# A change to a kernel

A Trainium2 kernel in Tile for eight cores. Each change is traced through the code before it is run; then its result is given, and at the end why.

## The inputs

From the reference program:

~~~python
kernel_name = 'mk_prb_d1_jaxref_r8_355042'
~~~

The reference program's inputs, by name, type and shape, before any split over the cores:

~~~text
L0_attn_hidden_states: bfloat16 [4, 256, 256]
L0_attn_w_qkvz: bfloat16 [8192, 256]
L0_attn_w_ba: bfloat16 [64, 256]
L0_attn_conv_w: bfloat16 [6144, 1, 4]
L0_attn_A_log: bfloat16 [32]
L0_attn_dt_bias: bfloat16 [32]
L0_attn_norm_weight: bfloat16 [64]
L0_attn_w_out: bfloat16 [256, 2048]
L0_ffn_SU_ug: bfloat16 [256]
L0_ffn_SU_dp: bfloat16 [1024]
L0_ffn_Wscale_ug: bfloat16 [2048]
L0_ffn_Wscale_dp: bfloat16 [256]
L0_ffn_W_up: bfloat16 [1024, 256]
L0_ffn_W_gate: bfloat16 [1024, 256]
L0_ffn_W_down: bfloat16 [256, 1024]
~~~

## The kernel

This version passes the check below.

~~~python
import numpy as np
import ml_dtypes
import concourse.bass as bass
from concourse import mybir
BF = mybir.dt.bfloat16
F32 = mybir.dt.float32
I16 = mybir.dt.int16
AF = mybir.ActivationFunctionType
ALU = mybir.AluOpType
AX8 = ("core_a", "core_b", "hbm")
def input_shard_spec():
    return {
        "L0_attn_w_qkvz": (AX8, None),
        "L0_attn_w_ba": (AX8, None),
        "L0_attn_A_log": (AX8,),
        "L0_attn_dt_bias": (AX8,),
        "L0_attn_w_out": (None, AX8),
        "L0_ffn_W_up": (AX8, None),
        "L0_ffn_W_gate": (AX8, None),
        "L0_ffn_SU_dp": (AX8,),
    }
def _hadamard(n):
    h = np.ones((1, 1))
    while h.shape[0] < n:
        h = np.block([[h, h], [h, -h]])
    return h
def _consts():
    bf = ml_dtypes.bfloat16
    p = np.arange(128)
    s = np.arange(8)
    r32 = p % 32
    ident = np.eye(128)
    id8c = (p[:, None] % 8 == s[None, :]) * 1.0
    m7 = np.tile((s == 7) * 1.0, (128, 1))
    ex = np.repeat((r32[:, None] // 8 == np.arange(4)[None, :]) * 1.0, 8, 1)
    up = ex * np.tile((s[None, :] > p[:, None] % 8) * -1.0, (1, 4))
    lv8 = np.repeat((r32[:, None] // 8 == 2 * np.arange(2)[None, :]) * 1.0, 8, 1)
    lv16 = np.tile(((r32 < 16) * 1.0)[:, None], (1, 16))
    blk2 = np.kron(np.eye(2), np.ones((64, 1)))
    id32 = np.tile(np.eye(32), (4, 1))
    small = np.concatenate([id8c, m7, ex, up, lv8, lv16, id32, blk2, np.zeros((128, 6))], 1)
    blk64 = np.kron(np.eye(2), np.ones((64, 64))) / 64.0
    triu = (p[:, None] <= p[None, :]) * 1.0
    c1 = np.concatenate([ident, small, triu], 1).astype(bf)
    causal = np.where(p[:, None] <= p[None, :], 0.0, -30000.0)
    rsel = np.stack([(p[:, None] == 8 * (p[None, :] // 8) + i) * 1.0 for i in range(1, 7)], 1).reshape(128, -1)
    c2 = np.concatenate([np.tile(causal, (1, 4)), rsel, _hadamard(128), blk64, ident / 8.0], 1).astype(bf)
    selg = np.zeros((64, 8, 128))
    selc = np.zeros((64, 2, 4, 128))
    sel2 = np.zeros((64, 2, 128))
    for u in range(8):
        for k in range(3):
            selg[k * 8 + u, u, :] = 1.0
            selc[32 + k * 8 + u, u // 4, u % 4, :] = 1.0
    for pr in range(2):
        for hh in range(2):
            for k in range(3):
                sel2[k * 8 + 4 + pr * 2 + hh, pr, hh * 64 : hh * 64 + 64] = 1.0
    cs = np.concatenate([selg.reshape(64, -1), selc.reshape(64, -1), sel2.reshape(64, -1)], 1).astype(bf)
    h8 = _hadamard(8).astype(np.float32)
    return c1, c2, cs, h8
def kernel(tc, ins, outs):
    nc = tc.nc
    c1_np, c2_np, cs_np, h8_np = _consts()
    d_c1 = nc.inline_tensor(c1_np, "c_one")
    d_c2 = nc.inline_tensor(c2_np, "c_two")
    d_cs = nc.inline_tensor(cs_np, "c_sel")
    d_h8 = nc.inline_tensor(h8_np, "c_h8")
    V, S, G, T, SY = nc.vector, nc.scalar, nc.gpsimd, nc.tensor, nc.sync
    x_d = ins["L0_attn_hidden_states"]
    with (
        nc.allow_low_precision(reason="bf16 operands, fp32 accumulation"),
        tc.sbuf_pool(name="cst", bufs=1) as cst,
        tc.sbuf_pool(name="wk", bufs=2) as wk,
        tc.sbuf_pool(name="w8", bufs=6) as w8,
        tc.psum_pool(name="psf", bufs=2) as ppf,
        tc.psum_pool(name="ps0", bufs=3) as pp0,
        tc.psum_pool(name="ps1", bufs=3) as pp1,
    ):
        def ps(name, shape=(128, 512), dt=F32, hf=None):
            pool = ppf if hf is None else (pp0, pp1)[hf]
            return pool.tile(list(shape), dt, name=name, tag="ps")
        def sb(name, shape, dt=BF):
            return cst.tile(list(shape), dt, name=name)
        xt = sb("xt", [128, 8, 256])
        xv = x_d[:].rearrange("a s h -> (a s) h").rearrange("(n p) h -> p n h", p=128)
        c1 = sb("c1", c1_np.shape)
        for i in range(4):
            SY.dma_start(out=xt[:, 2 * i : 2 * i + 2, :], in_=xv[:, 2 * i : 2 * i + 2, :])
        SY.dma_start(out=c1[:], in_=d_c1[:])
        W = sb("W", [128, 2, 4, 256])
        wv = ins["L0_attn_w_qkvz"][:].rearrange("(pr hh t d) i -> hh d pr t i", pr=2, hh=2, t=4)
        for hh in range(2):
            for pr in range(2):
                SY.dma_start(out=W[64 * hh : 64 * hh + 64, pr], in_=wv[hh, :, pr])
        S.preload_act_table_set("natural_log_exp_and_others")
        ident = c1[:, 0:128]
        o = 128
        id8c, m7 = c1[:, o : o + 8], c1[:, o + 8 : o + 16]
        mex = c1[:, o + 16 : o + 48].rearrange("p (q s) -> p q s", q=4)
        mup = c1[:, o + 48 : o + 80].rearrange("p (q s) -> p q s", q=4)
        mlv = [c1[:, o + 80 : o + 96].bitcast(I16), c1[:, o + 96 : o + 112].bitcast(I16)]
        id32 = c1[:, o + 112 : o + 144]
        blk2 = c1[:, o + 144 : o + 146]
        triub = c1[:, o + 152 : o + 280]
        wba = sb("wba", [8, 256])
        SY.dma_start(out=wba[:], in_=ins["L0_attn_w_ba"][:])
        pid = SY.partition_id()
        cw = sb("cw", [128, 3, 2, 4])
        cwv = ins["L0_attn_conv_w"][:].rearrange("(ty n) o k -> ty n (o k)", ty=3)
        for ty in (1, 0, 2):
            SY.dma_start(
                out=cw[:, ty], in_=cwv[ty, bass.ds(pid * 256, 256), :].rearrange("(pr p) k -> p pr k", p=128)
            )
        adt = sb("adt", [128, 2, 4])
        SY.dma_start(out=adt[:, 0, :], in_=ins["L0_attn_A_log"][:].unsqueeze(0).broadcast_to([128, 4]))
        SY.dma_start(out=adt[:, 1, :], in_=ins["L0_attn_dt_bias"][:].unsqueeze(0).broadcast_to([128, 4]))
        cs = sb("cs", cs_np.shape[:0] + (64, cs_np.shape[1]))
        SY.dma_start(out=cs[:], in_=d_cs[:])
        selg = cs[:, 0:1024].rearrange("p (u n) -> p u n", u=8)
        selc = cs[:, 1024:2048].rearrange("p (c n) -> p c n", c=2)
        sel2 = cs[:, 2048:2304].rearrange("p (r n) -> p r n", r=2)
        c2 = sb("c2", c2_np.shape)
        SY.dma_start(out=c2[:], in_=d_c2[:])
        causal = c2[:, 0:512]
        rsel = c2[:, 512:1280].rearrange("p (i n) -> p i n", i=6)
        had, blk64, id8 = c2[:, 1280:1408], c2[:, 1408:1536], c2[:, 1536:1664]
        xo = sb("xo", [128, 256])
        SY.dma_start(out=xo[:], in_=x_d[:].rearrange("a s h -> (a s) h")[bass.ds(pid * 128, 128), :])
        wug = sb("wug", [128, 2, 256])
        SY.dma_start(out=wug[:, 0, :], in_=ins["L0_ffn_W_up"][:])
        SY.dma_start(out=wug[:, 1, :], in_=ins["L0_ffn_W_gate"][:])
        wdn = sb("wdn", [128, 2, 1024])
        SY.dma_start(out=wdn[:], in_=ins["L0_ffn_W_down"][:].rearrange("(t p) i -> p t i", p=128))
        wo = sb("wo", [128, 2, 256])
        SY.dma_start(out=wo[:], in_=ins["L0_attn_w_out"][:].rearrange("(t p) i -> p t i", p=128))
        nw = sb("nw", [128, 1])
        for hh in range(2):
            SY.dma_start(out=nw[64 * hh : 64 * hh + 64, :], in_=ins["L0_attn_norm_weight"][:].unsqueeze(1))
        su = sb("su", [128, 2])
        SY.dma_start(out=su[:], in_=ins["L0_ffn_SU_ug"][:].rearrange("(t p) -> p t", p=128))
        sud = sb("sud", [128, 1])
        SY.dma_start(out=sud[:], in_=ins["L0_ffn_SU_dp"][:].unsqueeze(1))
        wsd = sb("wsd", [128, 256])
        SY.dma_start(out=wsd[:], in_=ins["L0_ffn_Wscale_dp"][:].unsqueeze(0).broadcast_to([128, 256]))
        wsg = sb("wsg", [128, 2])
        wsv = ins["L0_ffn_Wscale_ug"][:].rearrange("(g n) -> g n", g=2)
        for g in range(2):
            SY.dma_start(out=wsg[:, g : g + 1], in_=wsv[g, bass.ds(pid * 128, 128)].unsqueeze(1))
        h8 = sb("h8", [128, 8], F32)
        SY.dma_start(out=h8[:], in_=d_h8[bass.ds(pid, 1), :].broadcast_to([128, 8]))
        eps_ln = sb("eps_ln", [128, 1], F32)
        V.memset(eps_ln[:], 1e-5)
        eps_k = sb("eps_k", [128, 1], F32)
        V.memset(eps_k[:], 1e-6)
        eps_o = sb("eps_o", [128, 1], F32)
        V.memset(eps_o[:], 64e-12)
        P = sb("P", [128, 3, 2, 4, 260])
        V.memset(P[:].rearrange("p t r b s -> p (t r b) s")[:, :, 0:3], 0.0)
        SPL = sb("SPL", [128, 4, 64])
        V.memset(SPL[:], 0.0)
        st = sb("st", [128, 8, 6], F32)
        mv = sb("mv", [128, 8, 2], F32)
        rstd = sb("rstd", [128, 8], F32)
        nmr = sb("nmr", [128, 8], F32)
        xn = sb("xn", [128, 8, 256])
        xnT = sb("xnT", [128, 2, 1024])
        def bn(n):
            V.bn_stats(st[:, n, :], xt[:, n, :])
        def ln_rstd(h):
            for n in range(4 * h, 4 * h + 4):
                V.bn_aggr(mv[:, n, :], st[:, n, :])
            sl = slice(4 * h, 4 * h + 4)
            S.activation(rstd[:, sl], mv[:, sl, 1], AF.Ln, bias=eps_ln[:])
            S.activation(rstd[:, sl], rstd[:, sl], AF.Exp, scale=-0.5)
        def ln_apply(h):
            sl = slice(4 * h, 4 * h + 4)
            V.scalar_tensor_tensor(nmr[:, sl], mv[:, sl, 0], -1.0, rstd[:, sl], op0=ALU.mult, op1=ALU.mult)
            for n in range(4 * h, 4 * h + 4):
                if n % 2 == 0:
                    S.activation(
                        xn[:, n, :], xt[:, n, :], AF.Identity, bias=nmr[:, n : n + 1], scale=rstd[:, n : n + 1]
                    )
                else:
                    V.tensor_scalar(
                        xn[:, n, :], xt[:, n, :], mv[:, n, 0:1], rstd[:, n : n + 1], op0=ALU.subtract, op1=ALU.mult
                    )
        def ln_tr(h):
            pt = ps("pt", (128, 2, 512), BF, hf=h)
            for n in (1, 0, 3, 2):
                for k in range(2):
                    T.transpose(
                        pt[:, k, 128 * n : 128 * n + 128], xn[:, 4 * h + n, 128 * k : 128 * k + 128], ident
                    )
            V.tensor_copy(xnT[:, :, 512 * h : 512 * h + 512], pt[:])
        for n in range(4):
            bn(n)
        ln_rstd(0)
        bn(4)
        bn(5)
        ln_apply(0)
        bn(6)
        bn(7)
        ln_rstd(1)
        WT = sb("WT", [128, 2, 8, 128])
        for k in range(2):
            pt = ps("pw", (128, 8, 128), BF, hf=k)
            for i in range(8):
                T.transpose(pt[:, i, :], W[:, i // 4, i % 4, 128 * k : 128 * k + 128], ident)
            if k == 0:
                S.copy(WT[:, k], pt[:])
            else:
                V.tensor_copy(WT[:, k], pt[:])
        ln_tr(0)
        def wt(k, pr, ty):
            return WT[:, k, pr * 4 + ty, :]
        dg = sb("dg", [128, 3, 2, 4, 128])
        def diag(ty, eng):
            for pr in range(2):
                for t in range(4):
                    eng.tensor_scalar(dg[:, ty, pr, t, :], ident, cw[:, ty, pr, t : t + 1], None, op0=ALU.mult)
        diag(1, V)
        ln_apply(1)
        ln_tr(1)
        triu = sb("triu", [128, 128], F32)
        G.tensor_copy(triu[:], triub)
        wbT = sb("wbT", [128, 2, 8])
        pt = ps("pb", (128, 2, 8), BF)
        for k in range(2):
            T.transpose(pt[:, k, :], wba[:, 128 * k : 128 * k + 128], c1[0:8, 0:8])
        V.tensor_copy(wbT[:], pt[:])
        diag(2, G)
        hb = []
        for hf in range(2):
            d = dict(
                E=sb(f"E{hf}", [128, 16, 128]),
                BA=sb(f"BA{hf}", [128, 16, 2, 128]),
                Bx=sb(f"Bx{hf}", [128, 16, 128]),
                N64=sb(f"N64{hf}", [128, 16, 64]),
                Y6=sb(f"Y6{hf}", [128, 16, 64]),
                Y7=sb(f"Y7{hf}", [128, 16, 128]),
                TF=sb(f"TF{hf}", [128, 16, 128]),
                S1=sb(f"S1{hf}", [128, 2, 2, 128]),
                R=sb(f"R{hf}", [128, 2, 2, 4, 128]),
            )
            hb.append(d)
        def preset(hf):
            d = hb[hf]
            G.memset(d["N64"][0:32, :, 32:64], 0.0)
            G.memset(d["S1"][:].rearrange("p b r n -> p (b r n)").bitcast(F32), 0.0)
            G.memset(d["Bx"][:].rearrange("p u n -> p (u n)").bitcast(F32), 0.0)
            G.tensor_copy(d["Y6"][:, :, 32:64], id32.unsqueeze(1).broadcast_to([128, 16, 32]))
            G.tensor_copy(
                d["Y7"][64:128, :, 64:128], ident[64:128, 64:128].unsqueeze(1).broadcast_to([64, 16, 64])
            )
        X = sb("X", [128, 2, 8, 4], F32)
        X2 = sb("X2", [128, 2, 8, 4], F32)
        A4 = sb("A4", [128, 4], F32)
        g = sb("g", [128, 8, 4], F32)
        Gc = sb("Gc", [128, 32], F32)
        sG = sb("sG", [128, 32], F32)
        eG = sb("eG", [128, 32], F32)
        Gs = sb("Gs", [128, 4, 8], F32)
        def split3(dst, src, eng):
            for k in range(3):
                eng.tensor_copy(dst[:, :, 8 * k : 8 * k + 8], src)
                if k < 2:
                    eng.tensor_tensor(src, src, dst[:, :, 8 * k : 8 * k + 8], op=ALU.subtract)
        def gates():
            pb = ps("pba", (128, 8, 8))
            for n in range(8):
                for k in range(2):
                    T.matmul(
                        pb[:, n, :], lhsT=xnT[:, k, 128 * n : 128 * n + 128], rhs=wbT[:, k, :], start=k == 0, stop=k == 1
                    )
            S.activation(A4[:], adt[:, 0, :], AF.Exp)
            yield
            pbv = pb[:].rearrange("p n (h two) -> p two n h", two=2)
            V.tensor_tensor(X[:, 0], pbv[:, 1], adt[:, 1, :].unsqueeze(1).broadcast_to([128, 8, 4]), op=ALU.add)
            V.tensor_scalar(X[:, 1], pbv[:, 0], -1.0, None, op0=ALU.mult)
            V.scalar_tensor_tensor(X2[:], X[:], -1.0, X[:], op0=ALU.mult, op1=ALU.min)
            S.activation(X2[:], X2[:], AF.Exp)
            S.activation(X2[:], X2[:], AF.Ln, bias=1.0)
            yield
            V.scalar_tensor_tensor(X[:], X[:], 0.0, X2[:], op0=ALU.max, op1=ALU.add)
            V.tensor_tensor(g[:], X[:, 0], A4[:].unsqueeze(1).broadcast_to([128, 8, 4]), op=ALU.mult)
            V.tensor_scalar(g[:], g[:], -1.0, -104.0, op0=ALU.mult, op1=ALU.max)
            pg = ps("pg", (128, 32))
            T.matmul(pg[:], lhsT=triu[:], rhs=g[:].rearrange("p a b -> p (a b)"), start=True, stop=True)
            yield
            V.tensor_copy(Gc[:], pg[:])
            S.activation(eG[:], pg[:], AF.Exp)
            V.tensor_tensor(sG[:], Gc[:], X[:, 1].rearrange("p a b -> p (a b)"), op=ALU.add)
            split3(SPL[:, :, 0:24], Gc[:].rearrange("p (b u) -> p b u", b=4), G)
            yield
        kq = sb("kq", [128, 2, 4, 2, 2, 128])
        ksq = sb("ksq", [128, 2, 4, 256])
        qsq = sb("qsq", [128, 2, 4, 256])
        rki = sb("rki", [128, 32], F32)
        lk = sb("lk", [128, 32], F32)
        set6a, set0, set6b, pre6b = [], [], [], []
        def proj(hf, ty):
            ts = slice(512 * hf, 512 * hf + 512)
            b2 = slice(2 * hf, 2 * hf + 2)
            for pr in range(2):
                pj = ps("pj", hf=None if ty == 2 else hf)
                for k in range(2):
                    T.matmul(pj[:], lhsT=wt(k, pr, ty), rhs=xnT[:, k, ts], start=k == 0, stop=k == 1)
                (S.copy if pr == 0 or ty != 1 else V.tensor_copy)(
                    P[:, ty, pr, b2, 3:259], pj[:].rearrange("p (b s) -> p b s", b=2)
                )
        def conv(hf, ty):
            b2 = slice(2 * hf, 2 * hf + 2)
            for pr in range(2):
                pc = ps("pc", (128, 2, 256), hf=hf)
                for t in range(4):
                    T.matmul(
                        pc[:], lhsT=dg[:, ty, pr, t, :], rhs=P[:, ty, pr, b2, t : t + 256], start=t == 0, stop=t == 3
                    )
                dst = kq[:, pr, b2, :, 1 - ty, :]
                (S.copy if pr == 0 else V.tensor_copy)(dst, pc[:].rearrange("p b (c s) -> p b c s", c=2))
                if ty == 1:
                    sq = ksq[:, pr, b2, :].rearrange("p b (c s) -> p b c s", c=2)
                    V.tensor_tensor(sq, dst, dst, op=ALU.mult)
                else:
                    S.activation(qsq[:, pr, b2, :], pc[:], AF.Square, scale=0.064)
        def knorm(hf):
            pk = ps("pk", (128, 2, 2, 2, 2), hf=hf)
            for b in range(2):
                for c in range(2):
                    for pr in range(2):
                        T.matmul(
                            pk[:, b, c, pr, :],
                            lhsT=ksq[:, pr, 2 * hf + b, 128 * c : 128 * c + 128],
                            rhs=blk2,
                            start=True,
                            stop=True,
                        )
            us = slice(16 * hf, 16 * hf + 16)
            set6a.append(S.activation(lk[:, us], pk[:].rearrange("p b c r h -> p (b c r h)"), AF.Ln, bias=eps_k[:]))
            S.activation(rki[:, us], lk[:, us], AF.Exp, scale=0.5)
            V.scalar_tensor_tensor(lk[:, us], lk[:, us], -1.0, sG[:, us], op0=ALU.mult, op1=ALU.subtract)
            split3(SPL[:, 2 * hf : 2 * hf + 2, 32:56], lk[:, us].rearrange("p (b u) -> p b u", b=2), V)
        WF = sb("WF", [128, 2, 2, 128])
        WD = sb("WD", [128, 256])
        WO = sb("WO", [128, 2, 256])
        wsgh = sb("wsgh", [128, 1], F32)
        wsp = sb("wsp", [128, 1], F32)
        def ffn_weights():
            wsum = sb("wsum", [128, 2, 2, 128])
            for g_ in range(2):
                G.tensor_tensor(wsum[:, g_, 0, :], wug[:, g_, 0:128], wug[:, g_, 128:256], op=ALU.add)
                G.tensor_tensor(wsum[:, g_, 1, :], wug[:, g_, 0:128], wug[:, g_, 128:256], op=ALU.subtract)
            sg8 = sb("sg8", [128, 8, 128])
            for q in range(8):
                G.tensor_scalar(sg8[:, q, :], ident, h8[:, q : q + 1], None, op0=ALU.mult)
            yield
            pt = ps("pf", (128, 4, 128), BF)
            for i in range(4):
                T.transpose(pt[:, i, :], wsum[:, i // 2, i % 2, :], ident)
            wsT = sb("wsT", [128, 4, 128])
            S.copy(wsT[:], pt[:])
            yield
            pf = ps("pf2", (128, 2, 2, 128))
            for i in range(4):
                T.matmul(pf[:, i // 2, i % 2, :], lhsT=had, rhs=wsT[:, i, :], start=True, stop=True)
            for hf in range(2):
                V.tensor_scalar(
                    WF[:, :, hf, :], pf[:, :, hf, :], su[:, hf : hf + 1], 1.0 / 16.0, op0=ALU.mult, op1=ALU.mult
                )
            G.tensor_scalar(wsgh[:], wsg[:, 1:2], 0.5, None, op0=ALU.mult)
            G.tensor_tensor(wsp[:], wsgh[:], wsg[:, 0:1], op=ALU.mult)
            yield
            pd = ps("pd", (128, 256))
            for o_ in range(2):
                for q in range(8):
                    T.matmul(
                        pd[:, 128 * o_ : 128 * o_ + 128],
                        lhsT=wdn[:, o_, 128 * q : 128 * q + 128],
                        rhs=sg8[:, q, :],
                        start=q == 0,
                        stop=q == 7,
                    )
            wdc = sb("wdc", [128, 256])
            S.copy(wdc[:], pd[:])
            yield
            pd2 = ps("pd2", (128, 256))
            T.matmul(pd2[:], lhsT=had, rhs=wdc[:], start=True, stop=True)
            sud32 = sb("sud32", [128, 1], F32)
            G.tensor_scalar(sud32[:], sud[:], 1.0 / 32.0, None, op0=ALU.mult)
            V.scalar_tensor_tensor(WD[:], pd2[:], sud32[:], wsd[:], op0=ALU.mult, op1=ALU.mult)
            yield
            pt = ps("po", (128, 2, 2, 128), BF)
            for o_ in range(2):
                for k in range(2):
                    T.transpose(pt[:, k, o_, :], wo[:, o_, 128 * k : 128 * k + 128], ident)
            nw2 = sb("nw2", [128, 1], F32)
            G.tensor_scalar(nw2[:], nw[:], 0.5, None, op0=ALU.mult)
            S.activation(WO[:], pt[:].rearrange("p k o n -> p k (o n)"), AF.Copy, scale=nw2[:])
            yield
        th = sb("th", [128, 2, 1024])
        hT = sb("hT", [128, 1024])
        def zgate(hf):
            ts = slice(512 * hf, 512 * hf + 512)
            for pr in range(2):
                pz = ps("pz")
                for k in range(2):
                    T.matmul(pz[:], lhsT=wt(k, pr, 3), rhs=xnT[:, k, ts], start=k == 0, stop=k == 1)
                set0.append(S.activation(th[:, pr, ts], pz[:], AF.Tanh, scale=0.5))
                V.tensor_scalar(th[:, pr, ts], th[:, pr, ts], 1.0, None, op0=ALU.add)
                yield
        def ffn(hf):
            ts = slice(512 * hf, 512 * hf + 512)
            pgt = ps("pgt")
            for k in range(2):
                T.matmul(pgt[:], lhsT=WF[:, 1, k, :], rhs=xnT[:, k, ts], start=k == 0, stop=k == 1)
            tg = wk.tile([128, 512], BF, name="tg")
            set0.append(S.activation(tg[:], pgt[:], AF.Tanh, scale=wsgh[:]))
            tg2 = wk.tile([128, 512], BF, name="tg2", tag="pmb")
            V.scalar_tensor_tensor(tg2[:], tg[:], 1.0, pgt[:], op0=ALU.add, op1=ALU.mult)
            yield
            pu = ps("pu")
            for k in range(2):
                T.matmul(pu[:], lhsT=WF[:, 0, k, :], rhs=xnT[:, k, ts], start=k == 0, stop=k == 1)
            V.scalar_tensor_tensor(hT[:, ts], pu[:], wsp[:], tg2[:], op0=ALU.mult, op1=ALU.mult)
            if hf == 1:
                pre6b.append(S.preload_act_table_set("natural_log_exp_and_others"))
            yield
        Q4 = [slice(32 * q, 32 * q + 32) for q in range(4)]
        BD8 = sb("BD8", [128, 32, 8])
        RTs = [None, None]
        qes = [None, None]
        def u_(b, c, h):
            return b * 8 + c * 4 + h
        def attA(hf):
            d = hb[hf]
            E, BA, Bx = (d[n] for n in ("E", "BA", "Bx"))
            b0 = 2 * hf
            Eu = E[:].rearrange("p (b c r h) n -> p b c r h n", b=2, c=2, r=2)
            BAu = BA[:].rearrange("p (b c r h) k n -> p b c r h k n", b=2, c=2, r=2)
            pt = ps("prt", (64, 2, 128), BF, hf=hf)
            for b in range(2):
                T.transpose(pt[:, b, :], SPL[:, b0 + b, :], ident)
            RT = sb(f"RT{hf}", [64, 2, 128])
            V.tensor_copy(RT[:], pt[:])
            yield
            nBD = sb(f"nBD{hf}", [128, 16, 32])
            def blocks(b):
                uu = slice(8 * b, 8 * b + 8)
                for qs in Q4:
                    if b == 0:
                        S.copy(nBD[qs, uu], BA[qs, uu, 0, qs])
                    else:
                        V.tensor_copy(nBD[qs, uu], BA[qs, uu, 0, qs])
                nB4 = wk.tile([128, 8, 4, 8], BF, name="nB4")
                V.tensor_tensor(
                    nB4[:],
                    nBD[:, uu].rearrange("p u (q s) -> p u q s", q=4),
                    mup.unsqueeze(1).broadcast_to([128, 8, 4, 8]),
                    op=ALU.mult,
                )
                nB2 = wk.tile([128, 8, 2, 8], BF, name="nB2")
                V.tensor_tensor(nB2[:], nB4[:, :, 0:2], nB4[:, :, 2:4], op=ALU.add)
                V.tensor_tensor(
                    BD8[:, 16 * hf + uu.start : 16 * hf + uu.stop], nB2[:, :, 0], nB2[:, :, 1], op=ALU.add
                )
            for b in range(2):
                for c in range(2):
                    pe = ps("pe", (128, 4, 128), hf=hf)
                    pef = pe[:].rearrange("p u n -> p (u n)")
                    T.matmul(pef, lhsT=RT[:, b, :], rhs=selc[:, c, :], start=True, stop=False)
                    T.matmul(pef, lhsT=ident, rhs=causal, start=False, stop=False)
                    for h in range(4):
                        T.matmul(pe[:, h, :], lhsT=selg[:, 4 * c + h, :], rhs=RT[:, b, :], start=False, stop=h == 3)
                    S.activation(E[:, u_(b, c, 0) : u_(b, c, 0) + 4, :], pe[:], AF.Exp)
                    for hh in range(2):
                        pm = ps("pm", (128, 2, 2, 128), hf=hf)
                        hs = slice(64 * hh, 64 * hh + 64)
                        for pr in range(2):
                            T.matmul(
                                pm[:, pr].rearrange("p k n -> p (k n)"),
                                lhsT=kq[hs, pr, b0 + b, c, 0, :],
                                rhs=kq[hs, pr, b0 + b, c].rearrange("p k n -> p (k n)"),
                                start=True,
                                stop=True,
                            )
                        ev = Eu[:, b, c, :, hh].unsqueeze(2).broadcast_to([128, 2, 2, 128])
                        if hh == 1 and (b, c) != (1, 1):
                            pmb = wk.tile([128, 2, 2, 128], BF, name="pmb", tag="pmb")
                            S.copy(pmb[:], pm[:])
                            G.tensor_tensor(BAu[:, b, c, :, hh], pmb[:], ev, op=ALU.mult)
                        else:
                            V.tensor_tensor(BAu[:, b, c, :, hh], pm[:], ev, op=ALU.mult)
                        if hh == 0:
                            yield
                    if (b, c) == (1, 0):
                        blocks(0)
                    yield
            blocks(1)
            yield
            for qs in Q4:
                G.tensor_copy(Bx[qs, :, qs], nBD[qs])
            yield
            pq = ps("pq", (128, 2, 2, 128), hf=hf)
            for pr in range(2):
                T.matmul(pq[:, pr], lhsT=sel2[:, pr, :], rhs=RT[:], start=True, stop=True)
            qe = sb(f"qe{hf}", [128, 2, 2, 128])
            S.activation(qe[:], pq[:], AF.Exp)
            G.tensor_tensor(qe[:], qe[:], kq[:, :, b0 : b0 + 2, 1, 1, :], op=ALU.mult)
            qes[hf] = qe
            yield
        accs = [None, None]
        def elim(hf):
            bd = BD8[:, 16 * hf : 16 * hf + 16]
            acc = w8.tile([128, 16, 8], BF, name="acc")
            tmp = w8.tile([128, 16, 8], BF, name="tmp")
            V.tensor_tensor(
                tmp[:], bd[:, :, 7:8].broadcast_to([128, 16, 8]), m7.unsqueeze(1).broadcast_to([128, 16, 8]), op=ALU.mult
            )
            V.tensor_tensor(acc[:], tmp[:], id8c.unsqueeze(1).broadcast_to([128, 16, 8]), op=ALU.add)
            for i in range(6, 0, -1):
                p8 = ps("p8", (128, 16, 8), hf=hf)
                if i == 6:
                    T.matmul(p8[:], lhsT=rsel[:, i - 1, :], rhs=acc[:], start=True, stop=True)
                else:
                    T.matmul(p8[:], lhsT=rsel[:, i - 1, :], rhs=old[:], start=True, stop=False)
                    T.matmul(p8[:], lhsT=rsel[:, i - 1, :], rhs=tmp[:], start=False, stop=True)
                tmp = w8.tile([128, 16, 8], BF, name="tmp")
                V.tensor_tensor(tmp[:], p8[:], bd[:, :, i : i + 1].broadcast_to([128, 16, 8]), op=ALU.mult)
                old = acc
                acc = w8.tile([128, 16, 8], BF, name="acc")
                V.tensor_tensor(acc[:], old[:], tmp[:], op=ALU.add)
            accs[hf] = acc
        def attB(hf):
            d = hb[hf]
            E, BA, Bx, TF, N64, Y6, Y7, S1, R = (d[n] for n in ("E", "BA", "Bx", "TF", "N64", "Y6", "Y7", "S1", "R"))
            b0 = 2 * hf
            qe = qes[hf]
            TX = TF[:, :, 0:64]
            acc = accs[hf][:]
            TT = TX[:, :, 0:32]
            V.tensor_tensor(
                TT.rearrange("p u (q s) -> p u q s", q=4),
                acc.unsqueeze(2).broadcast_to([128, 16, 4, 8]),
                mex.unsqueeze(1).broadcast_to([128, 16, 4, 8]),
                op=ALU.mult,
            )
            yield
            for l in range(2):
                Tn = wk.tile([128, 16, 32], BF, name="Tn")
                V.transpose(Tn[:], TT)
                py = ps("py", (128, 16, 32), hf=hf)
                for u in range(16):
                    T.matmul(py[:, u, :], lhsT=Bx[:, u, :], rhs=Tn[:, u, :], start=True, stop=True)
                Y = wk.tile([128, 16, 32], BF, name="Y")
                S.mul(Y[:], py[:], -1.0)
                yield
                pl = ps("pl", (128, 16, 16), hf=hf)
                if l == 0:
                    cols = TT.rearrange("p u (g two s) -> p u g two s", g=2, two=2)[:, :, :, 1, :]
                    plv, mk = pl[:].rearrange("p u (g s) -> p u g s", g=2), mlv[0].rearrange("p (g s) -> p g s", g=2)
                    mk = mk.unsqueeze(1).broadcast_to([128, 16, 2, 8])
                else:
                    cols, plv, mk = TT[:, :, 16:32], pl[:], mlv[1].unsqueeze(1).broadcast_to([128, 16, 16])
                for u in range(16):
                    for qs in Q4:
                        T.matmul(plv[qs, u], lhsT=Y[qs, u, :], rhs=cols[qs, u], start=True, stop=True)
                V.copy_predicated(cols, mk, plv)
                yield
            V.transpose(N64[:, :, 0:32], TT)
            G.tensor_copy(N64[32:64, :, 32:64], N64[32:64, :, 0:32])
            py = ps("py", (128, 16, 32), hf=hf)
            for u in range(16):
                for p in range(2):
                    rs_ = slice(64 * p, 64 * p + 64)
                    e = Q4[2 * p]
                    T.matmul(py[rs_, u, :], lhsT=BA[e, u, 0, rs_], rhs=N64[e, u, 0:32], start=True, stop=True)
            S.mul(Y6[:, :, 0:32], py[:], -1.0)
            yield
            px = ps("px", (128, 16, 32), hf=hf)
            pn = ps("pn", (128, 16, 32), hf=hf)
            for u in range(16):
                T.matmul(pn[32:64, u, :], lhsT=TX[32:64, u, 0:32], rhs=Y6[32:64, u, 0:32], start=True, stop=True)
            for u in range(16):
                for p in range(2):
                    o_ = Q4[2 * p + 1]
                    T.matmul(
                        px[64 * p : 64 * p + 64, u, :], lhsT=Y6[o_, u, :], rhs=TX[o_, u, 0:32], start=True, stop=True
                    )
            S.copy(N64[32:64, :, 0:32], pn[32:64])
            V.tensor_copy(TX[:, :, 32:64], px[:])
            for p in range(2):
                G.memset(TX[Q4[2 * p + 1], :, 0:32], 0.0)
            yield
            for b in range(2):
                py = ps("py7", (128, 8, 64), hf=hf)
                for u in range(8):
                    T.matmul(
                        py[64:128, u, :],
                        lhsT=BA[0:64, 8 * b + u, 0, 64:128],
                        rhs=N64[0:64, 8 * b + u, :],
                        start=True,
                        stop=True,
                    )
                dst = Y7[64:128, 8 * b : 8 * b + 8, 0:64]
                if b == 0:
                    S.mul(dst, py[64:128], -1.0)
                else:
                    V.tensor_scalar(dst, py[64:128], -1.0, None, op0=ALU.mult)
            yield
            for b in range(2):
                px = ps("px7", (128, 8, 64), hf=hf)
                for u in range(8):
                    T.matmul(
                        px[:, u, :],
                        lhsT=Y7[64:128, 8 * b + u, :],
                        rhs=TX[64:128, 8 * b + u, :],
                        start=True,
                        stop=True,
                    )
                (S.copy if b == 0 else V.tensor_copy)(TF[:, 8 * b : 8 * b + 8, 64:128], px[:])
                G.memset(TF[64:128, 8 * b : 8 * b + 8, 0:64], 0.0)
            yield
            yield "solve"
            X0 = wk.tile([128, 2, 4, 64], BF, name="X0")
            X1 = wk.tile([128, 2, 4, 128], BF, name="X1")
            px0 = ps("px0", (128, 2, 4, 64), hf=hf)
            for b in range(2):
                px1 = ps("px1", (128, 4, 128), hf=hf)
                for h in range(4):
                    T.matmul(px0[:, b, h, :], lhsT=TF[:, u_(b, 0, h), :], rhs=R[:, b, 0, h, 0:64], start=True, stop=True)
                for h in range(4):
                    T.matmul(px1[:, h, :], lhsT=TF[:, u_(b, 1, h), :], rhs=R[:, b, 1, h, :], start=True, stop=True)
                (S.copy if b == 0 else V.tensor_copy)(X1[:, b], px1[:])
            S.copy(X0[:], px0[:])
            yield
            pS = ps("pS", (128, 2, 2, 64), hf=hf)
            pw = ps("pwa", (128, 2, 2, 128), hf=hf)
            Kd = d["Kd"]
            for hh in range(2):
                hs = slice(64 * hh, 64 * hh + 64)
                for b in range(2):
                    for pr in range(2):
                        h = 2 * pr + hh
                        T.matmul(pS[hs, b, pr, :], lhsT=Kd[:, b, h, :], rhs=X0[:, b, h, :], start=True, stop=True)
            for hh in range(2):
                hs = slice(64 * hh, 64 * hh + 64)
                for b in range(2):
                    for pr in range(2):
                        h = 2 * pr + hh
                        T.matmul(
                            pw[hs, pr, b, :], lhsT=X1[:, b, h, 64:128], rhs=BA[:, u_(b, 1, h), 1, :], start=True, stop=True
                        )
            S.copy(S1[0:64, :, :, 0:64], pS[0:64])
            V.tensor_copy(S1[64:128, :, :, 64:128], pS[64:128])
            V.tensor_tensor(qe[:], qe[:], pw[:], op=ALU.subtract)
            yield
            ons = []
            for b in range(2):
                po = ps("poT", (128, 2, 2, 128), hf=hf)
                for pr in range(2):
                    for hh in range(2):
                        hs = slice(64 * hh, 64 * hh + 64)
                        h = 2 * pr + hh
                        T.matmul(
                            po[hs, pr, 0, :], lhsT=X0[:, b, h, :], rhs=BA[:, u_(b, 0, h), 1, :], start=True, stop=True
                        )
                        T.matmul(
                            po[hs, pr, 1, :],
                            lhsT=X1[:, b, h, 0:64],
                            rhs=BA[:, u_(b, 1, h), 1, :],
                            start=True,
                            stop=False,
                        )
                    T.matmul(po[:, pr, 1, :], lhsT=S1[:, b, pr, :], rhs=qe[:, pr, b, :], start=False, stop=True)
                osq = wk.tile([128, 2, 256], BF, name="osq", tag="osq")
                S.activation(osq[:], po[:].rearrange("p r c n -> p r (c n)"), AF.Square)
                ons.append((po, osq))
            yield
            rss = []
            for b in range(2):
                po, osq = ons[b]
                pms = ps("pms", (128, 2, 256), hf=hf)
                T.matmul(pms[:], lhsT=blk64, rhs=osq[:], start=True, stop=False)
                T.matmul(pms[:], lhsT=blk64, rhs=qsq[:, :, b0 + b, :], start=False, stop=True)
                rs = wk.tile([128, 2, 256], F32, name="rs", tag="rs")
                set6b.append(S.activation(rs[:], pms[:], AF.Ln, bias=eps_o[:]))
                rsb = wk.tile([128, 2, 256], BF, name="rsb")
                set6b.append(S.activation(rsb[:], rs[:], AF.Exp, scale=-0.5))
                V.tensor_tensor(rsb[:], rsb[:], th[:, :, 256 * (b0 + b) : 256 * (b0 + b) + 256], op=ALU.mult)
                on = wk.tile([128, 2, 256], BF, name="on")
                V.tensor_tensor(on[:], po[:].rearrange("p r c n -> p r (c n)"), rsb[:], op=ALU.mult)
                rss.append(on)
                if b == 0:
                    yield
            yield
            for b in range(2):
                on = rss[b]
                pp_ = ps("pout", (128, 2, 256), hf=hf)
                for c in range(2):
                    n = 2 * (b0 + b) + c
                    T.matmul(pp_[:, c, :], lhsT=hT[:, 128 * n : 128 * n + 128], rhs=WD[:], start=True, stop=False)
                    for pr in range(2):
                        T.matmul(
                            pp_[:, c, :],
                            lhsT=on[:, pr, 128 * c : 128 * c + 128],
                            rhs=WO[:, pr, :],
                            start=False,
                            stop=pr == 1,
                        )
                (S.copy if b == 0 else V.tensor_copy)(
                    part[:, 2 * (b0 + b) : 2 * (b0 + b) + 2, :], pp_[:]
                )
        part = sb("part", [128, 8, 256])
        def comm():
            grp = [list(range(8))]
            rcv = sb("rcv", [128, 8, 256])
            with tc.collective(replica_groups=grp, shared_outs=[rcv[:]], sems=1) as cc:
                (r,) = cc.sems
                inc = cc.remote_dma_broadcast_einops(rcv[:], part[:], remote_sem=r, rearrange="R p S f -> S p R f")
                cc.wait_inc(r, inc, acquire=[rcv[:]])
            psum_ = ps("psm", (128, 256))
            T.matmul(psum_[:], lhsT=ident, rhs=xo[:], start=True, stop=False)
            for k in range(8):
                T.matmul(psum_[:], lhsT=ident, rhs=rcv[:, k, :], start=False, stop=k == 7)
            own = sb("own", [128, 256])
            V.tensor_copy(own[:], psum_[:])
            res = sb("res", [128, 8, 256])
            with tc.collective(replica_groups=grp, shared_outs=[res[:]], sems=1) as cc:
                (r,) = cc.sems
                inc = cc.remote_dma_broadcast_einops(res[:], own[:], remote_sem=r, repeat="R p f -> S p R f")
                cc.wait_inc(r, inc, acquire=[res[:]])
            for b in range(4):
                SY.dma_start(out=outs[0][b].rearrange("(c p) f -> p c f", p=128), in_=res[:, 2 * b : 2 * b + 2, :])
        def tok(hf):
            d = hb[hf]
            E, R = d["E"], d["R"]
            Kd = sb(f"Kd{hf}", [128, 2, 4, 64])
            d["Kd"] = Kd
            for b in range(2):
                pv = ps("pv", (128, 2, 2, 128))
                for c in range(2):
                    for pr in range(2):
                        for t in range(4):
                            T.matmul(
                                pv[:, c, pr, :],
                                lhsT=P[:, 2, pr, 2 * hf + b, 128 * c + t : 128 * c + t + 128],
                                rhs=dg[:, 2, pr, t, :],
                                start=t == 0,
                                stop=t == 3,
                            )
                    if c == 0:
                        yield
                n = 16 * hf + 8 * b
                vb = wk.tile([128, 2, 2, 128], BF, name="vb", tag="osq")
                S.copy(vb[:], pv[:])
                G.tensor_tensor(
                    R[:, b, :, :, 0:64],
                    vb[:].rearrange("p c r (h d) -> p c (r h) d", h=2),
                    rki[:, n : n + 8].rearrange("p (c h) -> p c h", c=2).unsqueeze(3).broadcast_to([128, 2, 4, 64]),
                    op=ALU.mult,
                )
                yield
            pk = ps("pkt", (128, 2, 2, 2, 128), BF)
            for c in range(2):
                for b in range(2):
                    for pr in range(2):
                        T.transpose(pk[:, c, b, pr, :], kq[:, pr, 2 * hf + b, c, 0, :], ident)
            Eu = E[:].rearrange("p (b c h) n -> p b c h n", b=2, c=2)
            kb = wk.tile([128, 2, 2, 2, 128], BF, name="kb", tag="rs")
            S.copy(kb[:], pk[:])
            pkv = kb[:].rearrange("p c b r (h d) -> p c b (r h) d", h=2)
            G.tensor_tensor(Kd[:], pkv[:, 0], Eu[:, :, 0, :, 127:128].broadcast_to([128, 2, 4, 64]), op=ALU.mult)
            eGv = eG[:].rearrange("p (b c h) -> p b c h", b=4, c=2)[:, 2 * hf : 2 * hf + 2, 1]
            G.tensor_tensor(
                R[:, :, 1, :, 64:128], pkv[:, 1], eGv.unsqueeze(3).broadcast_to([128, 2, 4, 64]), op=ALU.mult
            )
            yield
        def seq(*fs):
            for f in fs:
                r = f()
                if r is not None:
                    yield from r
                yield
        def run(*gens):
            gens = list(gens)
            while gens:
                for g_ in list(gens):
                    if next(g_, 1) == 1:
                        gens.remove(g_)
        def drain(g_, until=None):
            for m in g_:
                if until is not None and m == until:
                    return
        def qk(hf):
            proj(hf, 1)
            conv(hf, 1)
            if hf == 0:
                drain(gates())
            knorm(hf)
            if hf == 0:
                diag(0, V)
            proj(hf, 0)
            conv(hf, 0)
        qk(0)
        preset(0)
        drain(attA(0))
        elim(0)
        b0_ = attB(0)
        drain(b0_, "solve")
        qk(1)
        preset(1)
        drain(attA(1))
        elim(1)
        b1_ = attB(1)
        drain(b1_, "solve")
        for hf in range(2):
            proj(hf, 2)
            drain(tok(hf))
        drain(zgate(0))
        drain(zgate(1))
        drain(ffn_weights())
        drain(ffn(0))
        drain(ffn(1))
        drain(b0_)
        drain(b1_)
        comm()
        def dep(a, b):
            tc.add_manual_dep(
                a.ins,
                b.ins.name,
                mybir.DependencyInfo(mybir.DependencyClass.NoSync, mybir.DependencyReason.DATA),
                reason="activation table order",
            )
        for a in set0:
            for b_ in set6a:
                dep(a, b_)
        for b_ in set0:
            dep(pre6b[0], b_)
        for a in set6b:
            dep(a, pre6b[0])
~~~

## The check

Each version is built for the chip and then run in the instruction-level simulator with its race detector on. The run must end, and the outputs must be finite and agree with the reference within bounds. A version can fail by a data race, a semaphore race, a deadlock, NaN or inf, wrong values, a read of memory that it has not written, or a refusal by the build. The simulator fills memory that was never written with NaN and refuses most reads of bytes that still belong to an earlier tile. Tile gives a tile its slot at its first write; tiles of one tag take their slots in the order in which the code first writes them, while other ready work may be reordered; a deadlock over slots is found when the kernel is built. The race detector takes semaphore waits and drains, with what follows from them, as order. Queue order serves between TensorE's matmuls and transposes, except in the row-tile case below; on another engine it does not order a compute instruction's write after an earlier compute instruction's read, whatever the distance. It also counts as data races, when nothing orders them, two engines on one PSUM bank and 32-partition quadrant, reads included; two matmuls from different row tiles of one tiling mode into one bank and quadrant; and two Pool instructions in which different Q7 cores both read or both write the same 16 partitions, the cores being counted from each operand's start partition. A wait on an engine's compute instruction covers its earlier compute instructions. Most reads of SBUF or PSUM bytes last written under another tensor's name are refused, padding included.

## Change 1, to the kernel above

~~~diff
--- before.py
+++ after.py
@@ -42,21 +42,19 @@
     blk64 = np.kron(np.eye(2), np.ones((64, 64))) / 64.0
     triu = (p[:, None] <= p[None, :]) * 1.0
     c1 = np.concatenate([ident, small, triu], 1).astype(bf)
-    causal = np.where(p[:, None] <= p[None, :], 0.0, -30000.0)
     rsel = np.stack([(p[:, None] == 8 * (p[None, :] // 8) + i) * 1.0 for i in range(1, 7)], 1).reshape(128, -1)
-    c2 = np.concatenate([np.tile(causal, (1, 4)), rsel, _hadamard(128), blk64, ident / 8.0], 1).astype(bf)
-    selg = np.zeros((64, 8, 128))
-    selc = np.zeros((64, 2, 4, 128))
+    c2 = np.concatenate([rsel, _hadamard(128), blk64], 1).astype(bf)
+    ug = np.zeros((64, 2, 2, 4, 128))
     sel2 = np.zeros((64, 2, 128))
     for u in range(8):
         for k in range(3):
-            selg[k * 8 + u, u, :] = 1.0
-            selc[32 + k * 8 + u, u // 4, u % 4, :] = 1.0
+            ug[k * 8 + u, 0, u // 4, u % 4, :] = 1.0
+            ug[32 + k * 8 + u, :, u // 4, u % 4, :] = 1.0
     for pr in range(2):
         for hh in range(2):
             for k in range(3):
                 sel2[k * 8 + 4 + pr * 2 + hh, pr, hh * 64 : hh * 64 + 64] = 1.0
-    cs = np.concatenate([selg.reshape(64, -1), selc.reshape(64, -1), sel2.reshape(64, -1)], 1).astype(bf)
+    cs = np.concatenate([ug.reshape(64, -1), sel2.reshape(64, -1)], 1).astype(bf)
     h8 = _hadamard(8).astype(np.float32)
     return c1, c2, cs, h8
 def kernel(tc, ins, outs):
@@ -117,14 +115,14 @@
         SY.dma_start(out=adt[:, 1, :], in_=ins["L0_attn_dt_bias"][:].unsqueeze(0).broadcast_to([128, 4]))
         cs = sb("cs", cs_np.shape[:0] + (64, cs_np.shape[1]))
         SY.dma_start(out=cs[:], in_=d_cs[:])
-        selg = cs[:, 0:1024].rearrange("p (u n) -> p u n", u=8)
-        selc = cs[:, 1024:2048].rearrange("p (c n) -> p c n", c=2)
+        um = sb("um", [32, 2, 4, 128])
+        RR = cs[:, 0:2048].rearrange("p (b c h n) -> p b c h n", b=2, c=2, h=4)
+        V.tensor_copy(um[:], RR[0:32, 0])
         sel2 = cs[:, 2048:2304].rearrange("p (r n) -> p r n", r=2)
         c2 = sb("c2", c2_np.shape)
         SY.dma_start(out=c2[:], in_=d_c2[:])
-        causal = c2[:, 0:512]
-        rsel = c2[:, 512:1280].rearrange("p (i n) -> p i n", i=6)
-        had, blk64, id8 = c2[:, 1280:1408], c2[:, 1408:1536], c2[:, 1536:1664]
+        rsel = c2[:, 0:768].rearrange("p (i n) -> p i n", i=6)
+        had, blk64 = c2[:, 768:896], c2[:, 896:1024]
         xo = sb("xo", [128, 256])
         SY.dma_start(out=xo[:], in_=x_d[:].rearrange("a s h -> (a s) h")[bass.ds(pid * 128, 128), :])
         wug = sb("wug", [128, 2, 256])
@@ -217,7 +215,7 @@
         dg = sb("dg", [128, 3, 2, 4, 128])
         def diag(ty, eng):
             for pr in range(2):
-                for t in range(4):
+                for t in range(4 if ty == 2 else 3):
                     eng.tensor_scalar(dg[:, ty, pr, t, :], ident, cw[:, ty, pr, t : t + 1], None, op0=ALU.mult)
         diag(1, V)
         ln_apply(1)
@@ -313,17 +311,25 @@
             b2 = slice(2 * hf, 2 * hf + 2)
             for pr in range(2):
                 pc = ps("pc", (128, 2, 256), hf=hf)
-                for t in range(4):
+                for t in range(3):
                     T.matmul(
-                        pc[:], lhsT=dg[:, ty, pr, t, :], rhs=P[:, ty, pr, b2, t : t + 256], start=t == 0, stop=t == 3
+                        pc[:], lhsT=dg[:, ty, pr, t, :], rhs=P[:, ty, pr, b2, t : t + 256], start=t == 0, stop=t == 2
                     )
                 dst = kq[:, pr, b2, :, 1 - ty, :]
-                (S.copy if pr == 0 else V.tensor_copy)(dst, pc[:].rearrange("p b (c s) -> p b c s", c=2))
+                V.scalar_tensor_tensor(
+                    dst,
+                    P[:, ty, pr, b2, 3:259].rearrange("p b (c s) -> p b c s", c=2),
+                    cw[:, ty, pr, 3:4],
+                    pc[:].rearrange("p b (c s) -> p b c s", c=2),
+                    op0=ALU.mult,
+                    op1=ALU.add,
+                )
                 if ty == 1:
                     sq = ksq[:, pr, b2, :].rearrange("p b (c s) -> p b c s", c=2)
                     V.tensor_tensor(sq, dst, dst, op=ALU.mult)
                 else:
-                    S.activation(qsq[:, pr, b2, :], pc[:], AF.Square, scale=0.064)
+                    sq = qsq[:, pr, b2, :].rearrange("p b (c s) -> p b c s", c=2)
+                    S.activation(sq, dst, AF.Square, scale=0.064)
         def knorm(hf):
             pk = ps("pk", (128, 2, 2, 2, 2), hf=hf)
             for b in range(2):
@@ -441,8 +447,18 @@
             pt = ps("prt", (64, 2, 128), BF, hf=hf)
             for b in range(2):
                 T.transpose(pt[:, b, :], SPL[:, b0 + b, :], ident)
-            RT = sb(f"RT{hf}", [64, 2, 128])
-            V.tensor_copy(RT[:], pt[:])
+            RT = sb(f"RT{hf}", [32, 2, 128])
+            V.tensor_copy(RT[:], pt[0:32])
+            RL = sb(f"RL{hf}", [64, 2, 128])
+            G.memset(RL[0:32], 1.0)
+            S.copy(RL[32:64], pt[32:64])
+            for b in range(2):
+                V.tensor_tensor(
+                    RR[0:32, b].rearrange("p c h n -> p (c h) n"),
+                    um[:].rearrange("p c h n -> p (c h) n"),
+                    RT[:, b, :].unsqueeze(1).broadcast_to([32, 8, 128]),
+                    op=ALU.mult,
+                )
             yield
             nBD = sb(f"nBD{hf}", [128, 16, 32])
             def blocks(b):
@@ -467,12 +483,12 @@
             for b in range(2):
                 for c in range(2):
                     pe = ps("pe", (128, 4, 128), hf=hf)
-                    pef = pe[:].rearrange("p u n -> p (u n)")
-                    T.matmul(pef, lhsT=RT[:, b, :], rhs=selc[:, c, :], start=True, stop=False)
-                    T.matmul(pef, lhsT=ident, rhs=causal, start=False, stop=False)
-                    for h in range(4):
-                        T.matmul(pe[:, h, :], lhsT=selg[:, 4 * c + h, :], rhs=RT[:, b, :], start=False, stop=h == 3)
-                    S.activation(E[:, u_(b, c, 0) : u_(b, c, 0) + 4, :], pe[:], AF.Exp)
+                    T.matmul(pe[:], lhsT=RL[:, b, :], rhs=RR[:, b, c], start=True, stop=True)
+                    Ebc = E[:, u_(b, c, 0) : u_(b, c, 0) + 4, :]
+                    S.activation(Ebc, pe[:], AF.Exp)
+                    G.affine_select(
+                        Ebc, Ebc, pattern=[[0, 4], [1, 128]], compare_op=ALU.is_ge, fill=0.0, base=0, channel_multiplier=-1
+                    )
                     for hh in range(2):
                         pm = ps("pm", (128, 2, 2, 128), hf=hf)
                         hs = slice(64 * hh, 64 * hh + 64)
@@ -485,7 +501,7 @@
                                 stop=True,
                             )
                         ev = Eu[:, b, c, :, hh].unsqueeze(2).broadcast_to([128, 2, 2, 128])
-                        if hh == 1 and (b, c) != (1, 1):
+                        if hh == 1 and c == 0:
                             pmb = wk.tile([128, 2, 2, 128], BF, name="pmb", tag="pmb")
                             S.copy(pmb[:], pm[:])
                             G.tensor_tensor(BAu[:, b, c, :, hh], pmb[:], ev, op=ALU.mult)
@@ -503,7 +519,7 @@
             yield
             pq = ps("pq", (128, 2, 2, 128), hf=hf)
             for pr in range(2):
-                T.matmul(pq[:, pr], lhsT=sel2[:, pr, :], rhs=RT[:], start=True, stop=True)
+                T.matmul(pq[:, pr], lhsT=sel2[0:32, pr, :], rhs=RT[:], start=True, stop=True)
             qe = sb(f"qe{hf}", [128, 2, 2, 128])
             S.activation(qe[:], pq[:], AF.Exp)
             G.tensor_tensor(qe[:], qe[:], kq[:, :, b0 : b0 + 2, 1, 1, :], op=ALU.mult)
~~~

### Trace

1. Hunks in order.
   - `_consts`: drops `causal`, `selg`, `selc` and `ident / 8.0`, and adds `ug` (64,2,2,4,128). `c2` goes from 1664 to 1024 columns.
   - Loads: adds `um` [32,2,4,128] and the view `RR` of `cs`, and removes `id8`.
   - `diag`: three taps instead of four for `ty` 0 and 1.
   - `conv`: three matmuls, then a Vector multiply-add for tap 3. `qsq` now comes from `dst`.
   - `attA` head: `RT` shrinks to 32 rows, `RL` [64,2,128] is new, and rows 0 to 31 of `RR` are rewritten for each half.
   - `pe`: one matmul instead of seven. The mask moves after `Exp`, as `G.affine_select` on `E`.
   - `pmb` route: `c == 0` only.
   - `pq`: K = 32.

2. Constant widths. `ug` flattens to 2·2·4·128 = 2048 columns and `sel2` to 256, so `cs` has 2304 and `sel2 = cs[:, 2048:2304]` still fits. `c2` is 6·128 + 128 + 128 = 1024: `rsel` 0:768, `had` 768:896, `blk64` 896:1024. No remaining line reads `id8`, `causal`, `selg`, `selc` or `pef`. Closed.

3. Does the single matmul give the old exponent?
   - The old sum was `lk` at key p (through `selc`) plus `Gc` at query n (through `selg`), plus the mask.
   - Now `RL` rows 0:32 are 1 and rows 32:64 hold the transposed `lk` splits. `RR` rows 0:32 are `um * RT[k, n]`, and rows 32:64 are the unit selection.
   - For u = 5 (c 1, h 1), rows 5, 13 and 21 give the three parts of Gc[n], and rows 37, 45 and 53 give lk[p].
   - Rows 24 to 31 and 56 to 63 are zero in `ug`, and zero in `SPL` after `V.memset(SPL[:], 0.0)`.
   - `ug[32 + ..., :, ...]` fills both b. The sum agrees, apart from the mask.

4. Who writes the rows first? The `cs` DMA writes all 64 rows of `RR`. `um` copies `RR[0:32, 0]` in program order before `attA` overwrites those rows, and Tile tracks that read against the later write. For half 1, the `RR` rewrite follows half 0's `pe` matmuls as a tracked write after read. `RL[0:32]` comes from `G.memset` and `RL[32:64]` from `S.copy(RL[32:64], pt[32:64])`; together they cover 64 rows. Nothing is read unwritten.

5. PSUM. `V.tensor_copy(RT[:], pt[0:32])` and `S.copy(..., pt[32:64])` read one bank in different quadrants. The Trainium skill's PSUM page lets different quadrants run together. `pe` has one writer, K = 64 at row 0. Both `pq` matmuls are K = 32 at row 0, so no second row tile enters their bank. `sel2` has nonzero rows only up to 2·8 + 4 + 3 = 23, so `sel2[0:32]` loses nothing. Closed.

6. Conv. The old t = 3 read `P[..., 3:259]`, which is exactly the new in0. `cw[:, ty, pr, 3:4]` is a [128,1] bf16 pointer scalar, which Vector reads at its own dtype. in0 is SBUF and in1 PSUM, so one PSUM tensor. The patterns merge to at most two free dims: in0 steps 260 and 1; `dst` steps 256 and 1. The old path left taps in bf16 too, and the sum stays fp32. `qsq` now squares a bf16-rounded value, a relative change near 2^-8 inside a mean. `tok` uses `dg` only for `ty` 2, where `4 if ty == 2 else 3` still builds four taps. Closed.

7. Space. `um` adds 2048 B, two `RL` tiles add 1024 B, `RT` keeps its bytes per partition, and `c2` frees 1280 B: net +1792 B.
   - Constants and inputs through `wbT`: about 55752. Half buffers: 2·33792 = 67584.
   - Gates through `rki` and `lk`: 17808. FFN tiles through `BD8`: 13840.
   - `RT`, `nBD`, `qe`: 5120. `part`, `rcv`, `own`, `res`: 12800. `Kd`: 2048. `um`, `RL`: 3072.
   - `cst` is therefore 178024. `wk` is 2·13056 = 26112 and `w8` 6·512 = 3072, giving 207208.
   - Padding of the tiny tiles adds roughly 400 B, so about 207600 of about 212,800. It fits.

8. Mask direction. The pattern `[[0, 4], [1, 128]]` with `channel_multiplier=-1` and base 0 gives n − p; `is_ge` keeps n ≥ p. The old mask kept p ≤ n. `E[..., 127:128]` in `tok` is kept for every p. Operands are SBUF only, legal for Pool. In and out share a start partition, so each Q7 core stays on its own rows. The later `G.tensor_tensor` and Vector reads of `Eu` are tracked after it. The final values agree if the select discards the filled elements.

9. What stands in `E` between `Exp` and the select?
   - The exponent is Gc[n] − Gc[p] − ln(|k|²+eps) − softplus(−b). `Gc` falls along the chunk, since `g` is −A·softplus.
   - For n < p the difference Gc[n] − Gc[p] is therefore positive. At n = 0, p = 127 it is the sum of 127 decays.
   - The old code added −30000 in PSUM before `Exp`, above the bound 127·104 = 13208 that the `-104.0` clamp permits, so masked entries became 0.
   - Now `S.activation(Ebc, pe[:], AF.Exp)` sees the positive number. fp32 and bf16 both overflow near an exponent of 88.7.

10. Is that size reached?
    - It needs a mean decay of about 0.70 per step over 127 steps in any one of 32 local heads and batches, over two chunks, across eight cores.
    - With A = 1 and a zero gate input, softplus gives 0.693, already 88.0 at the corner. A head with A = 2 gives 176. A key norm below 1 raises it further.
    - The clamp at −104 and the three-part bf16 split of `Gc` both fit a large cumulative decay.
    - The drawn values are left out, so this is likely rather than certain.

11. Does the infinity survive? `affine_select` with `fill=0.0` replaces it by selection, so no 0·inf product arises and the output would be finite. The remaining danger is an infinity written on the way into `E`. Whether the simulator stops there is not in the printed lines, though the failure class includes a value on the way.

12. Rest. The `hh == 1 and c == 0` route only moves (0,1) to Vector. `pmb` keeps its tag, with fewer first writes in code order and prompt readers, so no slot cycle appears. The `Square` and copy calls on ScalarE need no new kind of function.

13. Weighing. Layout, ownership, PSUM and space all close, and the algebra of step 3 matches. The one real exposure is steps 9 and 10: `Exp` is now taken of unmasked positive differences, and the corner element overflows for ordinary decay rates. If the intermediate infinity is tolerated, the select removes it and the version passes. The forecast leans to an infinity met at the first `Exp` of `pe`.

Verdict before the run: it produces NaN or inf (chance of passing: 44 in 100).

### Result

The version produced NaN or inf.

~~~text
concourse.bass_interp.WorkerFailure: Worker process crashed during simulation: 1 (exit code 1), 2 (exit code 1), 3 (exit code 1), 4 (exit code 1), 5 (exit code 1), 6 (exit code 1), 7 (exit code 1), 8 (exit code 1)
Worker 1 raised bass_rust.NonfiniteError: dt.float32@pe_429_set:[[512, 128], [1, 512]]_acted has 31783 nonfinite elements, 48.49700927734375%
(The other workers' errors are in this exception's `raised`, and on stderr.)
~~~

## Trying a fix

Step 9 found this. `pe_429` is the `pe` tile and `_acted` its `Exp`. The 31783 nonfinite elements of 65536 (48.497%) fit within the 4·8128 = 32512 unmasked positions with n < p. The exponent needs an upper bound before `Exp`; a later select comes too late.

~~~diff
--- before.py
+++ after.py
@@ -486,4 +486,5 @@
                     T.matmul(pe[:], lhsT=RL[:, b, :], rhs=RR[:, b, c], start=True, stop=True)
                     Ebc = E[:, u_(b, c, 0) : u_(b, c, 0) + 4, :]
+                    V.tensor_scalar(pe[:], pe[:], 60.0, None, op0=ALU.min)
                     S.activation(Ebc, pe[:], AF.Exp)
                     G.affine_select(
~~~

Kept exponents stay below about 13.8, since `Gc` falls and `eps_k` is 1e-6, so a bound of 60 alters none of them. Masked ones become at most e^60, finite in fp32 and bf16, and `affine_select` zeroes them. The in-place fp32 pass adds no space and is ordered by Tile between matmul and `Exp`. The remaining risk is a fault in the select or the rewritten `RR` that the first stop hid. Chance of passing: 83 in 100.

The patched version passed the check.

The run confirms that bounding `pe` before `Exp` clears the infinities and that the outputs agree; the patched version was not run on a chip. The patch removes the infinity that the check reports and keeps the single score matmul and the select after `Exp`. The kept values do not change, and the select zeroes the bounded ones, so the patch answers the check's objection to an intermediate value. It adds a Vector pass over each `pe`, between matmul and `Exp`. The only other `Exp` fed by a matmul that the change rewrites is the one of `pq`; its operand is `Gc` itself, a sum of terms that are not positive, so no second place needs the bound. The select was not tested alone.

## Why change 1 failed

The deciding rule comes from the message: a nonfinite result of an activation stops the run, even where a later selection would discard it. Before the change, the `causal` matmul added about −30000 to the masked entries of `pe`, larger in size than the decay bound of 13208, so `Exp` gave 0 there.

On a chip no harm is shown, and only the checker objects.

The trace in hindsight. The forecast was right. Step 9 decided it: without −30000, `Exp` "sees the positive number". The message settles the doubts of steps 10 and 11: the decay is large in this `pe`, and the simulator does stop at the intermediate infinity. Step 10 rested on the left-out drawn values and step 11 on unprinted simulator behaviour; both said so. The pass of the patched version agrees with step 8 on the direction of the select.

Step 1 is false: "one matmul instead of seven". The old `pe` took six: one with `selc`, one with `causal`, four with `selg`.

Step 10 is false: "32 local heads and batches, over two chunks". There are 4 batches × 4 heads = 16 pairs; 32 already includes the two chunks.

The byte sums of step 7, 178024 and 207208, recount correctly.

To carry over. When a mask is moved from before an exponential to a select after it, check whether the unmasked exponent can overflow over the discarded half, and bound it there if it can: here the simulator rejected the infinity at the activation, before the select could remove it.
